# A change to a kernel

A Trainium2 kernel in raw Bass. Each change is traced through the code before it is run; then its result is given, and at the end why.

## The inputs

From the reference program:

~~~python
kernel_name = 'mk_dlrm_tower_d1_rec_r8_4a1598'
~~~

The reference program's inputs, by name, type and shape:

~~~text
r_dense_t: float32 [512, 256]
ids: int32 [512, 26]
tbl_0: float32 [1250, 64]
tbl_1: float32 [125000, 64]
tbl_2: float32 [125000, 64]
tbl_3: float32 [125000, 64]
tbl_4: float32 [1250, 64]
tbl_5: float32 [12500, 64]
tbl_6: float32 [1250, 64]
tbl_7: float32 [1000, 64]
tbl_8: float32 [12500, 64]
tbl_9: float32 [12500, 64]
tbl_10: float32 [1000, 64]
tbl_11: float32 [1000, 64]
tbl_12: float32 [1000, 64]
tbl_13: float32 [12500, 64]
tbl_14: float32 [1000, 64]
tbl_15: float32 [12500, 64]
tbl_16: float32 [12500, 64]
tbl_17: float32 [1250, 64]
tbl_18: float32 [1250, 64]
tbl_19: float32 [1250, 64]
tbl_20: float32 [1000, 64]
tbl_21: float32 [12500, 64]
tbl_22: float32 [1000, 64]
tbl_23: float32 [1250, 64]
tbl_24: float32 [1000, 64]
tbl_25: float32 [1000, 64]
W_top1: float32 [768, 512]
b_top1: float32 [512]
W_top2: float32 [512, 256]
b_top2: float32 [256]
W_top3: float32 [256, 1]
L0_rec_Wd: float32 [128, 256]
L0_rec_gd: float32 [128]
L0_rec_bd: float32 [128]
L0_rec_Ws: float32 [128, 64]
L0_rec_gs: float32 [128]
L0_rec_bs: float32 [128]
L0_rec_Wsi: float32 [32, 26]
L0_rec_gsi: float32 [32]
L0_rec_bsi: float32 [32]
L0_rec_Wl: float32 [512, 528]
L0_rec_gl: float32 [512]
L0_rec_bl: float32 [512]
~~~

## The kernel

This version passes the check below. Parts that the changes do not touch are left out, as marked.

~~~python
from contextlib import ExitStack
import concourse.bass as bass
from concourse import mybir
F32 = mybir.dt.float32
F32R = mybir.dt.float32r
BF16 = mybir.dt.bfloat16
I32 = mybir.dt.int32
ALU = mybir.AluOpType
ACT = mybir.ActivationFunctionType
AX_X = mybir.AxisListType.X
P = 128
B = 512
N = 26
D = 64
E = 128
PR = 32
DD = 256
MAXD, DIMS = 512, 384
H1, H2 = 512, 256
EPS = 1e-5
BB = P // PR
R = BB * N
GT = 4
GB = BB * GT
KS = 8
TB = GB * KS
TILES = B // TB
G_LAG, S_LAG, Y_LAG, YN_LAG, Z_LAG = 1, 2, 3, 4, 5
OUTPUTS, NORMALISE, LAYER1, LAYER2, LAYER3 = 14, 18, 19, 21, 22
OUTPUT_PARTS = (0, 3, 11, 19, 27)
ACT_SPREAD = ((8, 0, (0, 1)), (9, 0, (2, 3)), (12, 1, (0, 1)), (13, 1, (2,)))
DVE_SPREAD = ((13, 1, (3,)),)
SPLIT = (11, 14)
LAST_ACT_SPREAD = ((8, 0, (0, 1)), (9, 0, (2, 3)), (12, 1, (0, 1)))
LAST_DVE_SPREAD = ((12, 1, (2, 3)),)
LAST_SPLIT = (11, 13)
LAST_OUTPUT_PARTS = (0, 9, 18, 27)
FILL = ()
BACK = LAYER3 // KS
STEPS = (TILES - 2) * KS + LAYER3 + 1
QC = 8
YW = PR + 2
NSPLIT = 9
COLS = {}
def _cols():
    at = 0
    for name, width in [("wsi", PR), ("gs", 1), ("gd", 1), ("bd", 1), ("gp", 1), ("bp", 1), ("gq", QC + 1),
                        ("bq", QC), ("gl", 3), ("bl", 3), ("b1", 4), ("b2", 2), ("w3", 2), ("bs", E)]:
        COLS[name] = (at, at + width)
        at += width
    return at
NPAR = _cols()
CC = {}
def _ccols():
    at = 0
    for name, width in [("ident", P), ("centre", P), ("ones", P), ("eps", 1), ("block", BB), ("mp", PR),
                        ("mq", QC * PR), ("split", 6)]:
        CC[name] = (at, at + width)
        at += width
    return at
NCON = _ccols()
def dlrm_program(nc, table, ids, par_d, con_d, ws_d, wd_d, dense_d, wl_d, wx_d, w1_d, w2_d, out):
    with ExitStack() as ctx:
        def sb(name, shape, dt=F32):
            return ctx.enter_context(nc.sbuf_tensor(name, shape, dt))
        def sem(name):
            return ctx.enter_context(nc.semaphore(name))
        par = sb("par", [P, NPAR])
# ... lines 69 to 82 left out
        dense = sb("dense", [P, 2, B])
        wl_raw = sb("wl_raw", [P, QC + 1, MAXD])
# ... lines 85 to 88 left out
        w1 = sb("w1", [P, 5, H1])
# ... lines 90 to 109 left out
        xrstd = sb("xrstd", [P, 4])
        emb = sb("emb", [R, KS, GT * D])
        embt = sb("embt", [P, 2, 2 * R])
        prod = sb("prod", [R, GT, D])
        evar = sb("evar", [R, 2, GT])
        estd = sb("estd", [R, 2, GT])
        erstd = sb("erstd", [R, 2, GT])
        embs = sb("embs", [R, 2, GT * D])
        smat = sb("smat", [P, 2, GB * PR], F32R)
        ysq = sb("ysq", [P, GB, PR])
# ... lines 120 to 122 left out
        yn = sb("yn", [P, 2, GB, YW])
        zs = sb("zs", [P, B // GB, GT, YW])
        feat = sb("feat", [P, QC + 1, B])
        feat_hi = sb("feat_hi", [P, QC + 1, TB], F32R)
# ... lines 127 to 130 left out
        zrstd = sb("zrstd", [P, 1])
        zrow = sb("zrow", [P, 3, P])
        zn = sb("zn", [P, 3, TB])
        dense_part = sb("dense_part", [P, 4, B])
        h1_sum = sb("h1_sum", [P, 4, TB])
        h1 = sb("h1", [P, 4, TB])
        h2 = sb("h2", [P, 2, TB])
        y_out = sb("y_out", [1, B])
        def pb(name):
            return ctx.enter_context(nc.psum_tensor(name, [P, 512], F32))
        ps_t, ps_g, ps_s, ps_z, ps_a, ps_b = (pb(f"ps_{n}") for n in "tgszab")
        ps_y = [pb(f"ps_y{n}") for n in range(2)]
        dense_banks = (ps_a, ps_b)
        tail_zt = (ps_t, ps_g, ps_s)
        tail_l1 = (ps_y[0], ps_y[1], ps_b, ps_z)
        tail_l2 = (ps_t, ps_g)
        def pv(name, rows=P):
            a, b = COLS[name]
            return par[0:rows, a:b]
        def cv(name, rows=P):
            a, b = CC[name]
            return con[0:rows, a:b]
        ids_in, par_in, con_in, ws_in = sem("ids_in"), sem("par_in"), sem("con_in"), sem("ws_in")
        dense_in, wd_in, wx_in, w1_in, w2_in = sem("dense_in"), sem("wd_in"), sem("wx_in"), sem("w1_in"), sem("w2_in")
        wl_in = [sem(f"wl_in{n}") for n in range(4)]
        emb_in = [sem(f"emb_in{k}") for k in range(KS)]
        out_done = sem("out_done")
        idx_done = sem("idx_done")
        cleared = sem("cleared")
        chain = sem("chain")
        ones_set, table_warm = sem("ones_set"), sem("table_warm")
        wsc_mm, gram_mm, wst_mm, sw_mm = sem("wsc_mm"), sem("gram_mm"), sem("wst_mm"), sem("sw_mm")
        fold_done = sem("fold_done")
        wsic_done, wsc_done, wsg_done = sem("wsic_done"), sem("wsc_done"), sem("wsg_done")
        wd_done, group_weights, rows_done = sem("wd_done"), sem("group_weights"), sem("rows_done")
        x_mm, xvar_done, xstd_done, xrow_done = sem("x_mm"), sem("xvar_done"), sem("xstd_done"), sem("xrow_done")
        xt_mm, xt_done, xsum_mm, xsum_done = sem("xt_mm"), sem("xt_done"), sem("xsum_mm"), sem("xsum_done")
        sel_done, fold_mm, wsum_done, wl_bias_done = sem("sel_done"), sem("fold_mm"), sem("wsum_done"), sem("wl_bias_done")
        fold_mean_done, wl_split = sem("fold_mean_done"), sem("wl_split")
        feat_hi_done, feat_lo_done = sem("feat_hi_done"), sem("feat_lo_done")
        wl_scaled, wl_folded = sem("wl_scaled"), sem("wl_folded")
        t_done, embt_done, quad_done, evar_done = sem("t_done"), sem("embt_done"), sem("quad_done"), sem("evar_done")
        estd_done, embs_done, s_done = sem("estd_done"), sem("embs_done"), sem("s_done")
# ... lines 174 to 179 left out
        zstd_done, zn_done, l1_done, h1_done = sem("zstd_done"), sem("zn_done"), sem("l1_done"), sem("h1_done")
        dense_mm, dense_part_done, sum_done = sem("dense_mm"), sem("dense_part_done"), sem("sum_done")
        h2_dve = sem("h2_dve")
        l2_done, h2_done, l3_done, y_ready = sem("l2_done"), sem("h2_done"), sem("l3_done"), sem("y_ready")
        block = ctx.enter_context(nc.Block())
        def wait(eng, s, value):
            if not isinstance(value, int) or value > 0:
                eng.wait_ge(s, value)
        def has(s):
            return not isinstance(s, int) or 0 <= s < TILES * KS
        def at(s, n):
            return isinstance(s, int) and s == n
        def tile_work(i, k, works, last_works=()):
            for pieces, first, end in ((works, 0, TILES - 1), (last_works, TILES - 1, TILES)):
                for offset, work in pieces:
                    t = i - offset // KS
                    if offset % KS == k and (first <= t < end if isinstance(t, int) else first == 0):
                        work(t)
        def spread(eng, copy, t, half, blocks, done):
            wait(eng, zs_done, KS * t + 4 * (half + 1))
            src = zs[:, bass.ds(KS * t + 4 * half, 4), :, :].rearrange("p k r c -> p c (k r)")
            dst = feat[:, :, bass.ds(TB * t + TB // 2 * half, TB // 2)].rearrange("p c (m j) -> p c m j", j=BB)
            for u in blocks:
                n = QC + 1 if u < 2 else QC
                for j in range(BB):
                    last = copy(dst[u * PR:(u + 1) * PR, 0:n, :, j], src[j * PR:(j + 1) * PR, u:u + 4 * (n - 1) + 1:4, :])
            last.then_inc(done, 1)
        def run_steps(eng, step):
            for i in range(BACK):
                for k in range(KS):
                    step(i, k)
            with eng.Fori(BACK, TILES) as i:
                for k in range(KS):
                    step(i, k)
            for s in range(TILES * KS, STEPS):
                step(s // KS, s % KS)
        @block.sync
        def _(sp):
            sp.dma_start(idx_all[:, :], ids).then_inc(ids_in, 16)
            sp.dma_start(ws2[:, :], ws_d).then_inc(ws_in, 16)
            sp.dma_start(con[:, :], con_d).then_inc(con_in, 16)
            sp.dma_start(par[:, :], par_d).then_inc(par_in, 16)
            sp.dma_start(wd[:, :, :], wd_d).then_inc(wd_in, 16)
            for n in range(4):
                if n > 1:
                    sp.wait_ge(emb_in[n - 2], 16 * GT)
                if n == 2:
                    sp.dma_start(dense[:, :, :], dense_d).then_inc(dense_in, 16)
                sp.dma_start(wl_raw[:, 2 * n:2 * n + 2, :], wl_d[:, 2 * n:2 * n + 2, :]).then_inc(wl_in[n], 16)
            sp.wait_ge(cleared, 2)
            sp.dma_start(wl_raw[0:PR, QC, :], wx_d).then_inc(wx_in, 16)
            for n in range(2):
                sp.wait_ge(emb_in[2 + n], 16 * GT)
                cs = slice(3 * n, 3 + 2 * n)
                sp.dma_start(w1[:, cs, :], w1_d[:, cs, :]).then_inc(w1_in, 16)
            sp.wait_ge(emb_in[4], 16 * GT)
            sp.dma_start(w2[:, :, :], w2_d).then_inc(w2_in, 16)
            sp.wait_ge(y_ready, TILES)
            sp.dma_start(out, y_out[0:1, :]).then_inc(out_done, 16)
            sp.wait_ge(out_done, 16)
        @block.gpsimd
        def _(pool):
            nc.gpsimd.memset(gram[:, :], 0.0).then_inc(cleared, 1)
            nc.gpsimd.memset(wl_raw[:, QC, :], 0.0).then_inc(cleared, 1)
            nc.gpsimd.memset(feat[:, QC, :], 0.0).then_inc(cleared, 1)
            nc.gpsimd.memset(wl_last[:, :], 0.0).then_inc(cleared, 1)
            pool.wait_ge(ids_in, 16)
            base = idx_all[:, B // BB:B // BB + 1]
            def gather_tile(i):
                for k in range(KS):
                    if k % 4 == 0:
                        wait(pool, embs_done, KS * i - KS + k + 4)
                        nc.gpsimd.tensor_tensor(idx[:, k:k + 4, :].rearrange("p k t -> p (k t)"),
                                                idx_all[:, bass.ds(KS * GT * i + k * GT, 4 * GT)],
                                                base.to_broadcast([R, 4 * GT]), ALU.add).then_inc(idx_done, 1)
                        pool.wait_ge(idx_done, 2 * i + k // 4 + 1)
                        nc.gpsimd.tensor_tensor(pace[:, :], base, base, ALU.add)
                    for t in range(GT):
                        nc.gpsimd.indirect_dma_start(
                            emb[:, k, t * D:(t + 1) * D], None, table,
                            bass.IndirectOffsetOnAxis(ap=idx[:, k, t:t + 1], axis=0)
                        ).then_inc(emb_in[k], 16)
            gather_tile(0)
            with pool.Fori(1, TILES) as i:
                gather_tile(i)
        @block.tensor
        def _(pe):
            mm = nc.tensor.matmul
            pe.wait_ge(con_in, 16)
            pe.wait_ge(ws_in, 16)
            mm(ps_t[:, 0:P], cv("centre"), ws2[:, :], start=True, stop=True).then_inc(wsc_mm, 1)
            pe.wait_ge(wsc_done, 1)
            mm(ps_g[:, 0:P], wsc[:, :], wsc[:, :], start=True, stop=True).then_inc(gram_mm, 1)
            pe.wait_ge(wsg_done, 1)
            nc.tensor.transpose(ps_s[:, 0:P], wsg[:, :], cv("ident")).then_inc(wst_mm, 1)
            pe.wait_ge(wsic_done, 1)
            mm(ps_z[0:NSPLIT, 0:PR], con[0:N, CC["ones"][0]:CC["ones"][0] + NSPLIT], wsic[0:N, :],
               start=True, stop=True).then_inc(sw_mm, 1)
            def x_project():
                pe.wait_ge(wd_done, 1)
                pe.wait_ge(dense_in, 16)
                for m in range(4):
                    for c in range(2):
                        last = mm(ps_a[:, m * E:(m + 1) * E], dense[:, c, m * P:(m + 1) * P], wd[:, c, :],
                                  start=c == 0, stop=c == 1)
                last.then_inc(x_mm, 1)
            def x_transpose():
                pe.wait_ge(xrow_done, 1)
                for m in range(4):
                    last = nc.tensor.transpose(ps_b[:, m * P:(m + 1) * P], xrow[:, m, :], cv("ident"))
                last.then_inc(xt_mm, 1)
            def x_sum():
                pe.wait_ge(xt_done, 1)
                mm(ps_b[0:1, :], con[:, CC["ones"][0]:CC["ones"][0] + 1], xt[:, :], start=True, stop=True).then_inc(xsum_mm, 1)
            def fold_bsi(chunks):
                if chunks[0] == 0:
                    pe.wait_ge(sel_done, 1)
                pe.wait_ge(wl_in[chunks[0] // 2], 16)
                for c in chunks:
                    last = mm(ps_a[0:PR + 1, :], sel[:, c, :], wl_raw[:, c, :], start=c == 0, stop=c == QC - 1)
                if c == QC - 1:
                    last.then_inc(fold_mm, 1)
                    pe.wait_ge(xsum_done, 1)
                    pe.wait_ge(wx_in, 16)
                    mm(ps_b[0:1, :], par[0:PR, COLS["bp"][0]:COLS["bp"][1]], wl_raw[0:PR, QC, :],
                       start=True, stop=True).then_inc(fold_mm, 1)
            def dense_product(o):
                if o == 0:
                    pe.wait_ge(wl_folded, 1)
                    pe.wait_ge(w1_in, 32)
                if o > 1:
                    pe.wait_ge(dense_part_done, o - 1)
                for c in range(2):
                    last = mm(dense_banks[o % 2][:, :], w1[:, 3 + c, o * P:(o + 1) * P], dense[:, c, :], start=c == 0, stop=c == 1)
                last.then_inc(dense_mm, 1)
            first_steps = {**{11 + o: (lambda o=o: dense_product(o)) for o in range(4)}, 1: x_project, 2: x_transpose, 3: lambda: (x_sum(), fold_bsi((0, 1))),
                           **{3 + n: (lambda n=n: fold_bsi((2 * n, 2 * n + 1))) for n in range(1, 4)}}
            products = [(w, feat_hi, c) for c in range(QC + 1) for w in (wl_hi, wl_lo)]
            low_from = len(products)
            products += [(wl_hi, feat_lo, c) for c in range(QC + 1)]
            def outputs(t, part, parts=OUTPUT_PARTS):
                if part == 0:
                    pe.wait_ge(feat_hi_done, 2 * t + 2)
                    pe.wait_ge(dense_part_done, 3)
                    wait(pe, zn_done, t)
                for n in range(parts[part], parts[part + 1]):
                    w, f, c = products[n]
                    if n < low_from:
                        pe.wait_ge(wl_split, c + 1)
                    if n == low_from:
                        pe.wait_ge(feat_lo_done, 2 * t + 2)
                    last = mm(ps_a[:, :], f[:, c, :], w[:, c, :], start=n == 0, stop=n == len(products) - 1)
                if part == len(parts) - 2:
                    last.then_inc(wl_done, 1)
            def z_transpose(t):
                pe.wait_ge(zrow_done, t + 1)
                for c in range(3):
                    last = nc.tensor.transpose(ps_a[:, c * TB:(c + 1) * TB], zrow[:, c, :], cv("ident"))
                last.then_inc(zt_mm, 1)
            def layer1(t, outs):
                if outs[0] == 0:
                    pe.wait_ge(zn_done, t + 1)
                    pe.wait_ge(dense_part_done, 4)
                    wait(pe, y_ready, t)
                for o in outs:
                    for c in range(3):
                        last = mm(ps_b[:, o * TB:(o + 1) * TB], w1[:, c, o * P:(o + 1) * P], zn[:, c, :], start=c == 0, stop=c == 2)
                if o == 3:
                    last.then_inc(l1_done, 1)
            def layer2(t):
                pe.wait_ge(h1_done, t + 1)
                pe.wait_ge(w2_in, 16)
                for o in range(2):
                    for c in range(4):
                        last = mm(ps_b[:, o * TB:(o + 1) * TB], w2[:, c, o * P:(o + 1) * P], h1[:, c, :],
                                  start=c == 0, stop=c == 3)
                last.then_inc(l2_done, 1)
            def layer3(t):
                pe.wait_ge(h2_done, t + 1)
                for c in range(2):
                    last = mm(ps_b[0:1, 2 * TB:3 * TB], par[:, COLS["w3"][0] + c:COLS["w3"][0] + c + 1], h2[:, c, :],
                              start=c == 0, stop=c == 1)
                last.then_inc(l3_done, 1)
            def step(i, k):
                s = KS * i + k
                if has(s):
                    wait(pe, embt_done, s)
                    for n in range(FILL[s] if isinstance(s, int) and s < len(FILL) else 0):
                        mm(ps_t[:, 2 * P:3 * P], cv("ident"), cv("ident"), start=True, stop=True)
                    pe.wait_ge(emb_in[k], 16 * GT * i + 16 * GT)
                    for h in range(2):
                        last = nc.tensor.transpose(ps_t[:, h * R:(h + 1) * R], emb[:, k, h * P:(h + 1) * P],
# ... lines 372 to 374 left out
                if has(g):
                    if at(g, 0):
                        pe.wait_ge(group_weights, 1)
                    pe.wait_ge(embt_done, g + 1)
                    wait(pe, prod_done, g)
                    for h in range(2):
                        last = mm(ps_g[0:R, h * P:(h + 1) * P], embt[:, slot, h * R:(h + 1) * R], gram[:, :],
# ... lines 382 to 384 left out
                if has(g):
                    if at(g, 0):
                        pe.wait_ge(fold_done, 1)
                    pe.wait_ge(embs_done, g + 1)
                    wait(pe, smat_lo, g)
                    for h in range(2):
                        last = mm(ps_s[:, h * P:(h + 1) * P], embs[:, slot, h * P:(h + 1) * P],
# ... lines 392 to 394 left out
                if has(g):
                    if at(g, 0):
                        pe.wait_ge(rows_done, 1)
                    pe.wait_ge(smat_lo, g + 1)
                    wait(pe, yn_done, g - 1)
                    mm(ps_y[slot][:, :], bs_row[:, :], sw_row[:, :, :], start=True, stop=False)
                    mm(ps_y[slot][:, :], wst_hi[:, :], smat[:, slot, :], start=False, stop=False)
                    mm(ps_y[slot][:, :], wst_lo[:, :], smat[:, slot, :], start=False, stop=True).then_inc(y_done, 1)
                g, slot = s - Z_LAG, (k - Z_LAG) % 2
                if has(g):
                    pe.wait_ge(yn_done, g + 1)
                    wait(pe, zs_done, g)
                    for b in range(GB):
                        j, r = b % BB, b // BB
# ... lines 409 to 446 left out
        def _(act):
            def eps(rows):
                return con[0:rows, CC["eps"][0]:CC["eps"][1]]
            act.wait_ge(ones_set, 1)
            nc.scalar.activation(xstd[:, 0:1], yn[:, 0, 0, PR + 1:PR + 2], ACT.Sqrt).then_inc(table_warm, 1)
            def x_variance():
                act.wait_ge(x_mm, 1)
                for m in range(4):
                    nc.scalar.activation(xsq[:, :], ps_a[:, m * E:(m + 1) * E], ACT.Square,
                                         accum_out=xvar[:, m:m + 1]).then_inc(xvar_done, 1)
                    act.wait_ge(xvar_done, m + 1)
                act.wait_ge(table_warm, 1)
                nc.scalar.activation(xstd[:, :], xvar[:, :], ACT.Sqrt, bias=eps(P), scale=1.0 / E).then_inc(xstd_done, 1)
            def x_affine():
                act.wait_ge(xt_mm, 1)
                nc.scalar.activation(xt[:, :], ps_b[:, :], ACT.Identity, bias=pv("bd"), scale=pv("gd")).then_inc(xt_done, 1)
            def wl_sums(chunks):
                for c in chunks:
                    if c == QC:
                        act.wait_ge(wx_in, 16)
                    else:
                        act.wait_ge(wl_in[c // 2], 16)
                    wait(act, wsum_done, c)
                    nc.scalar.activation(wl_pass[:, :], wl_raw[:, c, :], ACT.Copy, accum_out=wl_mean[:, c:c + 1]).then_inc(wsum_done, 1)
            def folded_weights():
                act.wait_ge(fold_mean_done, 1)
                act.wait_ge(cleared, 4)
                nc.scalar.activation(wl_last[PR:2 * PR, :], ps_a[0:PR, :], ACT.Identity, bias=fold_mean[0:PR, 2:3], scale=pv("gp", PR))
                nc.scalar.activation(wl_last[2 * PR:2 * PR + 1, :], ps_a[PR:PR + 1, :], ACT.Identity, bias=fold_mean[PR:PR + 1, 2:3])
                nc.scalar.activation(wl_last[3 * PR:3 * PR + 1, :], ps_b[0:1, :], ACT.Identity,
                                     bias=fold_mean[0:1, 3:4]).then_inc(wl_folded, 1)
            def wl_scale(chunks):
                act.wait_ge(wl_bias_done, 1)
                act.wait_ge(cleared, 4)
                for c in chunks:
                    rows, part = (P, wl_part[:, c % 2, :]) if c < QC else (PR, wl_last[0:PR, :])
                    wait(act, wl_split, c - 1 if c < QC else 0)
                    for dst in (part, wl_hi[0:rows, c, :]) if c < QC else (part,):
                        nc.scalar.activation(dst, wl_raw[0:rows, c, :], ACT.Identity,
                                             bias=wl_bias[0:rows, c:c + 1], scale=gg[0:rows, c:c + 1]).then_inc(wl_scaled, 1)
                    if c == QC:
                        act.wait_ge(wl_scaled, 2 * QC + 1)
                        act.wait_ge(wl_folded, 1)
                        nc.scalar.activation(wl_hi[:, c, :], wl_last[:, :], ACT.Copy).then_inc(wl_scaled, 1)
            wl_sums((0, 1, 2, 3))
            first_steps = {0: lambda: wl_sums((4, 5)), 1: lambda: (x_variance(), wl_sums((6,))),
                           2: lambda: (x_affine(), wl_sums((7, 8))), 10: folded_weights,
                           **{s: (lambda c=c: wl_scale((c,))) for c, s in enumerate((3, 4, 5, 6, 7, 11, 12, 14, 15))}}
            def copy(dst, src):
                return nc.scalar.activation(dst, src, ACT.Copy)
            def wait_features(t, half):
                last = isinstance(t, int) and t == TILES - 1
                act.wait_ge(feat_act, len(ACT_SPREAD) * t + (len(LAST_ACT_SPREAD) if half and last else 2 * (half + 1)))
                if half:
                    act.wait_ge(feat_dve, len(DVE_SPREAD) * (t + 1))
                wait(act, wl_done, t)
                act.wait_ge(xsum_done, 1)
            def feat_high(t, half):
                rows = bass.ds(TB * t + TB // 2 * half, TB // 2)
                nc.scalar.activation(feat_hi[:, :, half * TB // 2:(half + 1) * TB // 2], feat[:, :, rows], ACT.Copy).then_inc(feat_hi_done, 1)
            def deviation(t):
                act.wait_ge(wl_done, t + 1)
                nc.scalar.activation(zsq[:, :], ps_a[:, :], ACT.Square, accum_out=zvar[:, :]).then_inc(zsq_done, 1)
                act.wait_ge(zsq_done, t + 1)
                nc.scalar.activation(zstd[:, :], zvar[:, :], ACT.Sqrt, bias=eps(P), scale=1.0 / MAXD).then_inc(zstd_done, 1)
            def normalise(t):
                act.wait_ge(zrstd_done, t + 1)
                nc.scalar.activation(zrow[:, :, :], ps_a[:, 0:DIMS], ACT.Copy, scale=zrstd[:, 0:1]).then_inc(zrow_done, 1)
            def affine_z(c, src):
                gl, bl = COLS["gl"][0] + c, COLS["bl"][0] + c
                return nc.scalar.activation(zn[:, c, :], src, ACT.Identity, bias=par[:, bl:bl + 1], scale=par[:, gl:gl + 1])
            def take_transposed(t):
                act.wait_ge(zt_mm, t + 1)
                for c in range(3):
                    last = affine_z(c, ps_a[:, c * TB:(c + 1) * TB])
                last.then_inc(zn_done, 1)
            def relu1(t):
                act.wait_ge(sum_done, t + 1)
                nc.scalar.activation(h1[:, :, :], h1_sum[:, :, :], ACT.Relu).then_inc(h1_done, 1)
            def relu2(t):
                act.wait_ge(l2_done, t + 1)
                for o in range(2):
                    last = nc.scalar.activation(h2[:, o, :], ps_b[:, o * TB:(o + 1) * TB], ACT.Relu,
                                                bias=par[:, COLS["b2"][0] + o:COLS["b2"][0] + o + 1])
                last.then_inc(h2_done, 1)
            def result(t):
                act.wait_ge(l3_done, t + 1)
                nc.scalar.activation(y_out[0:1, bass.ds(TB * t, TB)], ps_b[0:1, 2 * TB:3 * TB], ACT.Copy).then_inc(y_ready, 1)
            def step(i, k):
                s = KS * i + k
                if has(s):
                    act.wait_ge(t_done, s + 1)
                    wait(act, quad_done, s - 1)
                    nc.scalar.activation(embt[:, k % 2, :], ps_t[:, 0:2 * R], ACT.Copy).then_inc(embt_done, 1)
                tile_work(i, k, ((NORMALISE, deviation),))
                tile_work(i, k, *([(offset, lambda t, half=half: wait_features(t, half)) for half, offset in enumerate(steps)]
                                  for steps in (SPLIT, LAST_SPLIT)))
                g, slot = s - YN_LAG, (k - YN_LAG) % 2
                if has(g):
                    act.wait_ge(yvar_done, g + 1)
                    nc.scalar.activation(ystd[:, slot, :], yvar[:, slot, :], ACT.Sqrt, bias=eps(P), scale=1.0 / PR).then_inc(ystd_done, 1)
                tile_work(i, k, *([(offset, lambda t, half=half: feat_high(t, half)) for half, offset in enumerate(steps)]
                                  for steps in (SPLIT, LAST_SPLIT)))
                g, slot = s - S_LAG, (k - S_LAG) % 2
                if has(g):
                    act.wait_ge(s_done, g + 1)
                    wait(act, y_done, g - 1)
                    for h in range(2):
                        nc.scalar.activation(smat[0:D, slot, h * 2 * P:(h + 1) * 2 * P], ps_s[h * D:(h + 1) * D, 0:2 * P],
                                             ACT.Copy).then_inc(smat_hi, 1)
                tile_work(i, k, ((NORMALISE, normalise),))
                g, slot = s - G_LAG, (k - G_LAG) % 2
                if has(g):
                    act.wait_ge(evar_done, g + 1)
                    nc.scalar.activation(estd[:, slot, :], evar[:, slot, :], ACT.Sqrt, bias=eps(R), scale=1.0 / E).then_inc(estd_done, 1)
                g, slot = s - Y_LAG, (k - Y_LAG) % 2
                if has(g):
                    act.wait_ge(y_done, g + 1)
                    wait(act, yvar_done, g)
                    nc.scalar.activation(ysq[:, :, :], ps_y[slot][:, :], ACT.Square).then_inc(ysq_done, 1)
                tile_work(i, k, ((LAYER3, relu2),))
                tile_work(i, k, ((LAYER2, relu1),))
                g = s - Z_LAG
                if has(g):
                    act.wait_ge(z_done, g + 1)
                    nc.scalar.activation(zs[:, bass.ds(g, 1), :, :], ps_z[:, 0:GT * YW], ACT.Copy).then_inc(zs_done, 1)
                tile_work(i, k, ((NORMALISE, take_transposed), (LAYER3, result)))
                tile_work(i, k, *([(offset, lambda t, half=half, us=us: spread(act, copy, t, half, us, feat_act))
                                   for offset, half, us in steps] for steps in (ACT_SPREAD, LAST_ACT_SPREAD)))
                if isinstance(s, int) and s in first_steps:
                    first_steps[s]()
            run_steps(act, step)
            def last_tile():
                t = TILES - 1
# ... lines 581 to 588 left out
                nc.scalar.activation(h2[:, 0, :], tail_l2[0][:, 0:TB], ACT.Relu,
                                     bias=par[:, COLS["b2"][0]:COLS["b2"][0] + 1]).then_inc(h2_done, 1)
                act.wait_ge(l3_done, t + 1)
                nc.scalar.activation(y_out[0:1, TB * t:TB * (t + 1)], ps_a[0:1, 0:TB], ACT.Copy).then_inc(y_ready, 1)
            last_tile()
        @block.vector
        def _(dve):
            v = nc.vector
            links = [0]
            def link(ins):
                links[0] += 1
                ins.then_inc(chain, 1)
                dve.wait_ge(chain, links[0])
# ... lines 602 to 604 left out
            v.tensor_copy(wsc[:, :], ps_t[:, 0:P]).then_inc(wsc_done, 1)
            v.tensor_scalar(wsg[:, :], ps_t[:, 0:P], pv("gs"), None, ALU.mult).then_inc(wsg_done, 1)
            link(v.reduce_sum(mean[:, 0:1], pv("wsi"), AX_X))
            link(v.tensor_scalar(mean[:, 1:2], mean[:, 0:1], 1.0 / PR, None, ALU.mult))
            v.tensor_scalar(wsic[:, :], pv("wsi"), mean[:, 1:2], None, ALU.subtract).then_inc(wsic_done, 1)
            dve.wait_ge(gram_mm, 1)
            dve.wait_ge(cleared, 1)
# ... lines 612 to 647 left out
            def x_normalise():
                dve.wait_ge(xstd_done, 1)
                link(v.reciprocal(xrstd[:, :], xstd[:, :]))
                v.tensor_tensor(xrow[:, :, :], ps_a[:, :].rearrange("p (m e) -> p m e", e=E),
                                xrstd[:, :].unsqueeze(2).to_broadcast([P, 4, E]), ALU.mult).then_inc(xrow_done, 1)
            def select():
                mp = cv("mp").unsqueeze(1).to_broadcast([P, QC, PR])
                mq = cv("mq").rearrange("p (c m) -> p c m", c=QC)
                bq = pv("bq")
                v.tensor_scalar(gg[:, :], pv("gq"), pv("gp"), None, ALU.mult)
                v.tensor_scalar(sel[:, :, PR], bq, pv("bp"), float(E), ALU.mult, ALU.mult)
                v.tensor_tensor(sel2[:, :, :], mp, bq.unsqueeze(2).to_broadcast([P, QC, PR]), ALU.mult)
                link(v.tensor_scalar(sel[:, :, 0:PR], mq, pv("bp"), None, ALU.mult))
                v.tensor_tensor(sel[:, :, 0:PR], sel[:, :, 0:PR], sel2[:, :, :], ALU.add).then_inc(sel_done, 1)
            def sum_feature():
                dve.wait_ge(xsum_mm, 1)
                dve.wait_ge(cleared, 3)
                v.memset(feat[2 * PR:2 * PR + 1, QC, :], 1.0)
                v.tensor_copy(feat[3 * PR:3 * PR + 1, QC, :], ps_b[0:1, :]).then_inc(xsum_done, 1)
            def wl_biases():
                dve.wait_ge(wsum_done, QC + 1)
                link(v.tensor_tensor(wl_bias[:, :], wl_mean[:, :], gg[:, :], ALU.mult))
                v.tensor_scalar(wl_bias[:, :], wl_bias[:, :], -1.0 / MAXD, None, ALU.mult).then_inc(wl_bias_done, 1)
            def fold_means():
                dve.wait_ge(fold_mm, 2)
                v.reduce_sum(fold_mean[0:PR + 1, 0:1], ps_a[0:PR + 1, :], AX_X)
                link(v.reduce_sum(fold_mean[0:1, 1:2], ps_b[0:1, :], AX_X))
                v.tensor_scalar(fold_mean[0:PR, 2:3], fold_mean[0:PR, 0:1], pv("gp", PR), -1.0 / MAXD, ALU.mult, ALU.mult)
                v.tensor_scalar(fold_mean[PR:PR + 1, 2:3], fold_mean[PR:PR + 1, 0:1], -1.0 / MAXD, None, ALU.mult)
                v.tensor_scalar(fold_mean[0:1, 3:4], fold_mean[0:1, 1:2], -1.0 / MAXD, None, ALU.mult).then_inc(fold_mean_done, 1)
            def wl_low(c):
                dve.wait_ge(wl_scaled, 2 * c + 2)
                part = wl_part[:, c % 2, :] if c < QC else wl_last[:, :]
                v.tensor_tensor(wl_lo[:, c, :], part, wl_hi[:, c, :].bitcast(F32), ALU.subtract).then_inc(wl_split, 1)
            def take_dense(o):
                dve.wait_ge(dense_mm, o + 1)
                b1 = COLS["b1"][0] + o
                v.tensor_scalar(dense_part[:, o, :], dense_banks[o % 2][:, :], par[:, b1:b1 + 1], None, ALU.add).then_inc(dense_part_done, 1)
            first_steps = {1: x_normalise, 2: lambda: (select(), wl_biases()), 4: lambda: (sum_feature(), wl_low(0)),
                           5: lambda: wl_low(1), 6: lambda: wl_low(2), 7: fold_means, 8: lambda: wl_low(3), 9: lambda: wl_low(4),
                           12: lambda: (take_dense(0), wl_low(5)), 13: lambda: take_dense(1),
                           14: lambda: (take_dense(2), wl_low(6)), 15: lambda: (take_dense(3), wl_low(7), wl_low(8))}
            def feat_low(t, half):
                dve.wait_ge(feat_hi_done, 2 * t + half + 1)
                part = slice(half * TB // 2, (half + 1) * TB // 2)
                rows = bass.ds(TB * t + TB // 2 * half, TB // 2)
                v.tensor_tensor(feat_lo[:, :, part], feat[:, :, rows], feat_hi[:, :, part].bitcast(F32),
                                ALU.subtract).then_inc(feat_lo_done, 1)
            def add_dense(t):
                dve.wait_ge(l1_done, t + 1)
                wait(dve, h1_done, t)
                v.tensor_tensor(h1_sum[:, :, :], ps_b[:, :].rearrange("p (o b) -> p o b", b=TB),
                                dense_part[:, :, bass.ds(TB * t, TB)], ALU.add).then_inc(sum_done, 1)
            def invert_deviation(t):
                dve.wait_ge(zstd_done, t + 1)
                v.reciprocal(zrstd[:, :], zstd[:, :]).then_inc(zrstd_done, 1)
            def step(i, k):
                s = KS * i + k
                g, slot, ring = s - G_LAG, (k - G_LAG) % 2, (k - G_LAG) % KS
                rows = emb[:, ring, :].rearrange("p (t d) -> p t d", d=D)
                if has(g):
                    dve.wait_ge(quad_done, g + 1)
                    v.tensor_tensor(prod[:, :, :], ps_g[0:R, 0:GT * D].rearrange("p (t d) -> p t d", d=D), rows, ALU.mult).then_inc(prod_done, 1)
                tile_work(i, k, ((NORMALISE, invert_deviation),))
                if has(g):
                    dve.wait_ge(prod_done, g + 1)
                    v.reduce_sum(evar[:, slot, :], prod[:, :, :], AX_X).then_inc(evar_done, 1)
                tile_work(i, k, ((LAYER2, add_dense),))
                g, slot = s - YN_LAG, (k - YN_LAG) % 2
                if has(g):
                    dve.wait_ge(ystd_done, g + 1)
                    wait(dve, z_done, g - 1)
                    v.reciprocal(yrstd[:, slot, :], ystd[:, slot, :]).then_inc(yrstd_done, 1)
                    if at(g, 0):
                        dve.wait_ge(xt_done, 1)
                    v.tensor_copy(yn[:, slot, :, PR], xt[:, bass.ds(GB * g, GB)])
                    dve.wait_ge(yrstd_done, g + 1)
                    v.tensor_tensor(yn[:, slot, :, 0:PR], ps_y[slot][:, :].rearrange("p (g q) -> p g q", q=PR),
                                    yrstd[:, slot, :].unsqueeze(2).to_broadcast([P, GB, PR]), ALU.mult).then_inc(yn_done, 1)
                g, slot = s - S_LAG, (k - S_LAG) % 2
                if has(g):
# ... lines 729 to 732 left out
                    last.then_inc(smat_lo, 1)
                tile_work(i, k, *([(offset, lambda t, half=half: feat_low(t, half)) for half, offset in enumerate(steps)]
                                  for steps in (SPLIT, LAST_SPLIT)))
                g, slot = s - G_LAG, (k - G_LAG) % 2
                if has(g):
                    dve.wait_ge(estd_done, g + 1)
                    v.reciprocal(erstd[:, slot, :], estd[:, slot, :]).then_inc(erstd_done, 1)
                    dve.wait_ge(erstd_done, g + 1)
                    wait(dve, s_done, g - 1)
                    v.tensor_tensor(embs[:, slot, :].rearrange("p (t d) -> p t d", d=D), rows,
                                    erstd[:, slot, :].unsqueeze(2).to_broadcast([R, GT, D]), ALU.mult).then_inc(embs_done, 1)
                g, slot = s - Y_LAG, (k - Y_LAG) % 2
                if has(g):
                    dve.wait_ge(ysq_done, g + 1)
                    v.reduce_sum(yvar[:, slot, :], ysq[:, :, :], AX_X).then_inc(yvar_done, 1)
                tile_work(i, k, *([(offset, lambda t, half=half, us=us: spread(dve, v.tensor_copy, t, half, us, feat_dve))
                                   for offset, half, us in steps] for steps in (DVE_SPREAD, LAST_DVE_SPREAD)))
                if isinstance(s, int) and s in first_steps:
                    first_steps[s]()
            run_steps(dve, step)
            def last_tile():
# ... lines 754 to 756 left out
                for c in range(3):
                    v.tensor_scalar(zrow[:, c, :], ps_a[:, c * P:(c + 1) * P], zrstd[:, :], None, ALU.mult).then_inc(zrow_done, 1)
                dve.wait_ge(h1_done, t)
                for o in range(4):
                    dve.wait_ge(l1_done, t + o + 1)
                    v.tensor_tensor(h1_sum[:, o, :], tail_l1[o][:, 0:TB], dense_part[:, o, TB * t:TB * (t + 1)], ALU.add).then_inc(sum_done, 1)
                dve.wait_ge(l2_done, t + 2)
                v.tensor_scalar(h2[:, 1, :], tail_l2[1][:, 0:TB], par[:, COLS["b2"][0] + 1:COLS["b2"][0] + 2], 0.0,
                                ALU.add, ALU.max).then_inc(h2_dve, 1)
            last_tile()
def kernel(**inputs):
# ... lines 768 to 773 left out
    def cols(x, n):
        return x.reshape(n, P).T
    par = np.zeros((P, NPAR), np.float32)
    def put(name, x):
        c0, c1 = COLS[name]
        par[:x.shape[0], c0:c1] = x
    gsi, bsi = a["L0_rec_gsi"], a["L0_rec_bsi"]
    put("wsi", np.tile(a["L0_rec_Wsi"].T, (BB, 1)))
# ... lines 782 to 784 left out
    put("gp", np.tile(gsi, 4)[:, None])
    put("bp", np.tile(bsi, 4)[:, None])
# ... lines 787 to 793 left out
    put("bs", np.tile(a["L0_rec_bs"], (NSPLIT, 1)))
    con = np.zeros((P, NCON), np.float32)
    rows = np.arange(P)
    def const(name, x):
        c0, c1 = CC[name]
        con[:x.shape[0], c0:c1] = x
# ... lines 800 to 813 left out
    w1 = a["W_top1"]
    arrays = {
        "table": np.concatenate(tables, axis=0),
        "ids": np.concatenate([a["ids"].reshape(B // GB, 2, 2, R).transpose(3, 0, 2, 1).reshape(R, B // BB),
                               np.tile(starts, BB)[:, None]], axis=1),
# ... lines 819 to 830 left out
    args = [nc.dram_tensor(f"in_{n}", x.shape, mybir.dt.from_np(x.dtype), kind="ExternalInput").ap() for n, x in arrays.items()]
    out = nc.dram_tensor("out", (1, B), F32, kind="ExternalOutput").ap()
# ... lines 833 to 836 left out
~~~

## The check

Each version is built for the chip and then run in the instruction-level simulator with its race detector on. The run must end, and the outputs must be finite and agree with the reference within bounds. A version can fail by a data race, a semaphore race, a deadlock, NaN or inf, wrong values, a read of memory that it has not written, or a refusal by the build. The simulator fills memory that was never written with NaN and refuses most reads of bytes that still belong to an earlier tile.

## Change 1, to the kernel above

~~~diff
--- before.py
+++ after.py
@@ -140,7 +140,6 @@
             return ctx.enter_context(nc.psum_tensor(name, [P, 512], F32))
         ps_t, ps_g, ps_s, ps_z, ps_a, ps_b = (pb(f"ps_{n}") for n in "tgszab")
         ps_y = [pb(f"ps_y{n}") for n in range(2)]
-        dense_banks = (ps_a, ps_b)
         tail_zt = (ps_t, ps_g, ps_s)
         tail_l1 = (ps_y[0], ps_y[1], ps_b, ps_z)
         tail_l2 = (ps_t, ps_g)
@@ -230,7 +229,7 @@
             sp.dma_start(wl_raw[0:PR, QC, :], wx_d).then_inc(wx_in, 16)
             for n in range(2):
                 sp.wait_ge(emb_in[2 + n], 16 * GT)
-                cs = slice(3 * n, 3 + 2 * n)
+                cs = slice(3 - 3 * n, 5 - 2 * n)
                 sp.dma_start(w1[:, cs, :], w1_d[:, cs, :]).then_inc(w1_in, 16)
             sp.wait_ge(emb_in[4], 16 * GT)
             sp.dma_start(w2[:, :, :], w2_d).then_inc(w2_in, 16)
@@ -299,28 +298,29 @@
                     last = mm(ps_a[0:PR + 1, :], sel[:, c, :], wl_raw[:, c, :], start=c == 0, stop=c == QC - 1)
                 if c == QC - 1:
                     last.then_inc(fold_mm, 1)
-                    pe.wait_ge(xsum_done, 1)
-                    pe.wait_ge(wx_in, 16)
-                    mm(ps_b[0:1, :], par[0:PR, COLS["bp"][0]:COLS["bp"][1]], wl_raw[0:PR, QC, :],
-                       start=True, stop=True).then_inc(fold_mm, 1)
+            def fold_bsi_x():
+                pe.wait_ge(dense_part_done, 4)
+                pe.wait_ge(wx_in, 16)
+                mm(ps_b[0:1, :], par[0:PR, COLS["bp"][0]:COLS["bp"][1]], wl_raw[0:PR, QC, :],
+                   start=True, stop=True).then_inc(fold_mm, 1)
             def dense_product(o):
                 if o == 0:
-                    pe.wait_ge(wl_folded, 1)
-                    pe.wait_ge(w1_in, 32)
-                if o > 1:
-                    pe.wait_ge(dense_part_done, o - 1)
+                    pe.wait_ge(w1_in, 16)
+                    pe.wait_ge(xsum_done, 1)
+                wait(pe, dense_part_done, o)
                 for c in range(2):
-                    last = mm(dense_banks[o % 2][:, :], w1[:, 3 + c, o * P:(o + 1) * P], dense[:, c, :], start=c == 0, stop=c == 1)
+                    last = mm(ps_b[:, :], w1[:, 3 + c, o * P:(o + 1) * P], dense[:, c, :], start=c == 0, stop=c == 1)
                 last.then_inc(dense_mm, 1)
-            first_steps = {**{11 + o: (lambda o=o: dense_product(o)) for o in range(4)}, 1: x_project, 2: x_transpose, 3: lambda: (x_sum(), fold_bsi((0, 1))),
-                           **{3 + n: (lambda n=n: fold_bsi((2 * n, 2 * n + 1))) for n in range(1, 4)}}
+            first_steps = {1: x_project, 2: x_transpose, 3: lambda: (x_sum(), fold_bsi((0, 1))),
+                           **{3 + 2 * n: (lambda n=n: fold_bsi((2 * n, 2 * n + 1))) for n in range(1, 4)},
+                           **{4 + 2 * o: (lambda o=o: dense_product(o)) for o in range(4)}, 12: fold_bsi_x}
             products = [(w, feat_hi, c) for c in range(QC + 1) for w in (wl_hi, wl_lo)]
             low_from = len(products)
             products += [(wl_hi, feat_lo, c) for c in range(QC + 1)]
             def outputs(t, part, parts=OUTPUT_PARTS):
                 if part == 0:
                     pe.wait_ge(feat_hi_done, 2 * t + 2)
-                    pe.wait_ge(dense_part_done, 3)
+                    pe.wait_ge(wl_folded, 1)
                     wait(pe, zn_done, t)
                 for n in range(parts[part], parts[part + 1]):
                     w, f, c = products[n]
@@ -339,7 +339,8 @@
             def layer1(t, outs):
                 if outs[0] == 0:
                     pe.wait_ge(zn_done, t + 1)
-                    pe.wait_ge(dense_part_done, 4)
+                    pe.wait_ge(wl_folded, 1)
+                    pe.wait_ge(w1_in, 32)
                     wait(pe, y_ready, t)
                 for o in outs:
                     for c in range(3):
@@ -490,8 +491,8 @@
                         nc.scalar.activation(wl_hi[:, c, :], wl_last[:, :], ACT.Copy).then_inc(wl_scaled, 1)
             wl_sums((0, 1, 2, 3))
             first_steps = {0: lambda: wl_sums((4, 5)), 1: lambda: (x_variance(), wl_sums((6,))),
-                           2: lambda: (x_affine(), wl_sums((7, 8))), 10: folded_weights,
-                           **{s: (lambda c=c: wl_scale((c,))) for c, s in enumerate((3, 4, 5, 6, 7, 11, 12, 14, 15))}}
+                           2: lambda: (x_affine(), wl_sums((7, 8))), 13: folded_weights,
+                           **{s: (lambda c=c: wl_scale((c,))) for c, s in enumerate((3, 4, 5, 6, 7, 10, 11, 14, 15))}}
             def copy(dst, src):
                 return nc.scalar.activation(dst, src, ACT.Copy)
             def wait_features(t, half):
@@ -545,6 +546,7 @@
                 if has(g):
                     act.wait_ge(yvar_done, g + 1)
                     nc.scalar.activation(ystd[:, slot, :], yvar[:, slot, :], ACT.Sqrt, bias=eps(P), scale=1.0 / PR).then_inc(ystd_done, 1)
+                tile_work(i, k, ((LAYER2, relu1),))
                 tile_work(i, k, *([(offset, lambda t, half=half: feat_high(t, half)) for half, offset in enumerate(steps)]
                                   for steps in (SPLIT, LAST_SPLIT)))
                 g, slot = s - S_LAG, (k - S_LAG) % 2
@@ -565,7 +567,6 @@
                     wait(act, yvar_done, g)
                     nc.scalar.activation(ysq[:, :, :], ps_y[slot][:, :], ACT.Square).then_inc(ysq_done, 1)
                 tile_work(i, k, ((LAYER3, relu2),))
-                tile_work(i, k, ((LAYER2, relu1),))
                 g = s - Z_LAG
                 if has(g):
                     act.wait_ge(z_done, g + 1)
@@ -682,11 +683,11 @@
             def take_dense(o):
                 dve.wait_ge(dense_mm, o + 1)
                 b1 = COLS["b1"][0] + o
-                v.tensor_scalar(dense_part[:, o, :], dense_banks[o % 2][:, :], par[:, b1:b1 + 1], None, ALU.add).then_inc(dense_part_done, 1)
+                v.tensor_scalar(dense_part[:, o, :], ps_b[:, :], par[:, b1:b1 + 1], None, ALU.add).then_inc(dense_part_done, 1)
             first_steps = {1: x_normalise, 2: lambda: (select(), wl_biases()), 4: lambda: (sum_feature(), wl_low(0)),
-                           5: lambda: wl_low(1), 6: lambda: wl_low(2), 7: fold_means, 8: lambda: wl_low(3), 9: lambda: wl_low(4),
-                           12: lambda: (take_dense(0), wl_low(5)), 13: lambda: take_dense(1),
-                           14: lambda: (take_dense(2), wl_low(6)), 15: lambda: (take_dense(3), wl_low(7), wl_low(8))}
+                           5: lambda: (take_dense(0), wl_low(1)), 6: lambda: wl_low(2), 7: lambda: (take_dense(1), wl_low(3)),
+                           8: lambda: wl_low(4), 9: lambda: take_dense(2), 11: lambda: (take_dense(3), wl_low(5)),
+                           12: lambda: wl_low(6), 13: fold_means, 15: lambda: (wl_low(7), wl_low(8))}
             def feat_low(t, half):
                 dve.wait_ge(feat_hi_done, 2 * t + half + 1)
                 part = slice(half * TB // 2, (half + 1) * TB // 2)
@@ -705,6 +706,7 @@
                 s = KS * i + k
                 g, slot, ring = s - G_LAG, (k - G_LAG) % 2, (k - G_LAG) % KS
                 rows = emb[:, ring, :].rearrange("p (t d) -> p t d", d=D)
+                tile_work(i, k, ((LAYER2, add_dense),))
                 if has(g):
                     dve.wait_ge(quad_done, g + 1)
                     v.tensor_tensor(prod[:, :, :], ps_g[0:R, 0:GT * D].rearrange("p (t d) -> p t d", d=D), rows, ALU.mult).then_inc(prod_done, 1)
@@ -712,7 +714,6 @@
                 if has(g):
                     dve.wait_ge(prod_done, g + 1)
                     v.reduce_sum(evar[:, slot, :], prod[:, :, :], AX_X).then_inc(evar_done, 1)
-                tile_work(i, k, ((LAYER2, add_dense),))
                 g, slot = s - YN_LAG, (k - YN_LAG) % 2
                 if has(g):
                     dve.wait_ge(ystd_done, g + 1)
~~~

### Trace

1. The hunks, in order.
   - `dense_banks` removed.
   - Sync queue: `cs = slice(3 - 3 * n, 5 - 2 * n)` reorders the two `w1` loads, both on `w1_in`.
   - PE: `fold_bsi` loses its second product, which becomes `fold_bsi_x` on `ps_b`. `dense_product` now uses only `ps_b`, with waits `w1_in` 16, `xsum_done` and `dense_part_done` o. `first_steps` is rescheduled, and `outputs` waits for `wl_folded`.
   - PE `layer1`: waits for `wl_folded` and `w1_in` 32 instead of `dense_part_done` 4.
   - ACT `first_steps`: `folded_weights` moves to 13; `wl_scale` 5 and 6 move to 10 and 11.
   - ACT `relu1` moves earlier in its step.
   - DVE: `take_dense` reads `ps_b`, and `first_steps` is rescheduled.
   - DVE `add_dense` moves to the head of its step.

2. Removed name. The printed uses of `dense_banks`, in `dense_product` and `take_dense`, are both replaced. Some parts of the kernel are left out. No printed use remains.

3. Slices of `w1`. n=0 gives `slice(3, 5)` and n=1 gives `slice(0, 3)`. The five chunks are covered once, in bounds. Chunks 3 and 4, which `dense_product` reads as `w1[:, 3 + c, ...]`, now come first.

4. What does `w1_in >= 16` mean? The first load is issued after `emb_in[2]` reaches 64, and the second after `emb_in[3]` reaches 64. Between the two `dma_start` calls the queue executes only `sp.wait_ge(emb_in[2 + n], 16 * GT)`. That concerns gathers, not the first `w1` load, so nothing printed makes the second issue wait for the first to land. Both do `.then_inc(w1_in, 16)`.

5. The Trainium skill (DMA: Bandwidth & Descriptors) says a DMA's 16 comes from engines that finish independently, and warns that two DMAs in flight on one semaphore can satisfy a threshold before the first has fully landed. For example, 10 increments of the first and 6 of the second make 16 while part of chunks 3 and 4 is still missing. It also says completion is not FIFO per issuing engine. The old code waited for 32, the sum of everything ever added to `w1_in`, so the mixture did not matter. Now `pe.wait_ge(w1_in, 16)` in `dense_product(0)` is a partial threshold.

6. Does another wait in that path rescue it? The other new wait is `xsum_done`, which comes from `sum_feature` after `xsum_mm` and `cleared` 3; it does not depend on `w1`. PE step 4 has already waited for `emb_in[4]` at 64 before its transpose, but that too says nothing of `w1_in`. The wait for 32 comes only in `layer1`, near step 19. So the ambiguity stands: different increments can meet this wait, and the read of `w1[:, 3:5]` rests on it.

7. Are other DMA semaphores used this way? `wl_in` has one semaphore per load. `emb_in[k]` receives four gathers a tile and is awaited at `16 * GT * i + 16 * GT`, the full count. `w2_in`, `dense_in` and `wx_in` have one printed load each. `w1_in` is the only printed partial one.

8. Could the new schedule stop first? PE places `fold_bsi` at 3, 5, 7, 9, dense products at 4, 6, 8, 10 and `fold_bsi_x` at 12, all distinct keys. `take_dense` 0..3 sits at DVE 5, 7, 9, 11. PE 6 waits for `dense_part_done` 1 (DVE 5), PE 8 for 2 (DVE 7), PE 10 for 3 (DVE 9) and PE 12 for 4 (DVE 11). `fold_means` at DVE 13 needs `fold_mm` 2, from PE 9 and 12, and ACT 13 then folds. The exact place of PE's `first_steps` inside a step is left out, but each of these producers is in an earlier step than its consumer, apart from DVE 13 to ACT 13, where ACT merely follows. `xsum_done` comes from DVE 4, and nothing in DVE 4 needs PE 5.

9. The weight split. ACT c=5 at 10 needs `wl_split` 4, given at DVE 7. c=6 at 11 needs 5, given at DVE 8. c=7 at 14 needs 6, given at DVE 11. DVE 11 needs `wl_scaled` 12, given at ACT 10; DVE 12 needs 14, given at ACT 11; DVE 15 needs 16 and 18, given at ACT 14 and 15. c=8 needs `wl_folded`, given at ACT 13. No cycle appears.

10. Bank `ps_a`. The fold group is open from PE 3 to 9; the dense products have left this bank, so no `start=True` of theirs clears its bits. `fold_means` and `folded_weights` then read it, and `outputs` waits for `wl_folded`, so the fold survives.

11. Bank `ps_b`. `x_sum` output is read by `sum_feature`, and `dense_product(0)` waits for `xsum_done`. Each next product waits for the previous copy through `wait(pe, dense_part_done, o)`. `fold_bsi_x` waits for 4. `layer1` waits for `wl_folded`, which follows `fold_mean_done`, `fold_mm` 2 and hence `dense_part_done` 4. The bank is ordered throughout.

12. Moved `add_dense` and `relu1`. `add_dense` needs `l1_done`. The exact PE lines around `layer1` are left out, so its split over steps is not traced. The printed lagged waits on PE for S and Y take `embs_done` and `smat_lo` of the preceding DVE step, which argues against a cycle. `wait(dve, h1_done, t)` still protects `h1_sum`, and `relu1` still waits for `sum_done`. `relu2(t-1)` has waited for `l2_done` t on ACT before `relu1(t)` overwrites `h1`.

13. Weighing. The banks and the schedule hold as far as printed. The fault is the wait for 16 on `w1_in` while two loads may be in flight on it: the count does not identify the load of chunks 3 and 4. A possible stale read of `w1` follows from the same cause, but the ambiguous wait is the earlier and schedule-independent defect. A semaphore race at the first dense product is the forecast. What remains for a pass is a detector that treats each load's 16 as one ordered increment.

Verdict before the run: it fails with a semaphore race (chance of passing: 14 in 100).

### Result

The version failed with a semaphore race.

~~~text
SemaphoreRace: PE (I-406) waits for semaphore $107 w1_in >= 16, which can be met by SP (I-67) (incremented it to 16) and also by SP (I-69) (incremented it to 32): on hardware the wait may pass after either.
~~~

## Trying a fix

Steps 5 and 6 found this: PE I-406 is the `w1_in` wait for 16 in `dense_product(0)`, and SP I-67 and I-69 are the two `w1` loads. The second must be issued only after the first's 16 arrive; ordering it on SP leaves every count unchanged.

~~~diff
--- before.py
+++ after.py
@@ -230,4 +230,5 @@
             for n in range(2):
                 sp.wait_ge(emb_in[2 + n], 16 * GT)
+                wait(sp, w1_in, 16 * n)
                 cs = slice(3 - 3 * n, 5 - 2 * n)
                 sp.dma_start(w1[:, cs, :], w1_d[:, cs, :]).then_inc(w1_in, 16)
~~~

For n=1 SP waits for `w1_in` at 16 before it issues the second load, so the uncounted increments follow the counted ones. PE's wait for 16 then means chunks 3 and 4, and the wait for 32 still means both loads. The first load needs nothing from PE after its issue, so no cycle arises. The left-out PE lines could still hide a fault in the moved `add_dense` and `relu1`, but the printed bank orders hold. Chance of passing: 87 in 100.

The patched version passed the check.

The pass confirms that ordering the second `w1` load behind the first removes the race; the patched version was not run on a chip. The patch cures the fault with more order than needed: the loads' overlap is given up, and the later `w2` load waits too. "The second must be issued only after the first's 16 arrive" is too strong: a separate semaphore for the first load would also do, with the wait for 32 in `layer1` lowered to 16.

## Why change 1 failed

An increment that a wait does not count is safe when it is ordered after that wait, or after the increments that the wait counted; here it was ordered after neither. The message reports that the increment of either load can meet the wait. The danger behind it, a first load not yet landed at 16, comes from the Trainium skill's page on DMA. A wrong result on the chip is possible, and no run shows it. The earlier wait for 32 took both loads whole.

The trace in hindsight. The forecast was right. Steps 4 and 5 decided it: two loads, one semaphore, a wait for half of the total, and nothing printed that puts the second issue after the first load's landing.

Step 7 holds for the printed DMA semaphores. `emb_in[k]` is also awaited below its final total, but the gathers of the next tile wait for `embs_done`, which follows the landing of the earlier ones. In step 13, "schedule-independent defect" is right of the ambiguous wait; it would be wrong of the data, which need not be stale on every schedule.

Steps 8 to 12 found no stop and no bank fault. The patched version keeps those lines, so its pass settles these doubts for the simulator. Step 8 rested on the unprinted place of PE's `first_steps`, and step 12 on unprinted lines around `layer1`. The place matters most for `xsum_done`: PE 4 waits for it, DVE 4 gives it in the same step number, and DVE 4 waits for `quad_done` 4 before that. That nothing in DVE 4 needs PE 5 does not by itself exclude a cycle within step 4.

To carry over. When a wait takes only part of what several DMAs add to a semaphore, check that no DMA which it does not count can be in flight on that semaphore before the counted ones have landed. Otherwise the wait must take the whole total, as the earlier wait for 32 did, or the loads need separate semaphores, or the uncounted load must be issued after the wait has passed or after the counted loads have landed.
